# A change to a kernel

A Trainium2 kernel in raw Bass. Each change is traced through the code before it is run; then its result is given, and at the end why.

## The inputs

From the reference program:

~~~python
kernel_name = 'mk_seq_postln_d1_jaxref_r8_8e675a'
~~~

The reference program's inputs, by name, type and shape:

~~~text
L0_attn_x: float32 [4, 512, 256]
L0_attn_Wq: float32 [256, 256]
L0_attn_bq: float32 [256]
L0_attn_Wk: float32 [256, 256]
L0_attn_bk: float32 [256]
L0_attn_Wv: float32 [256, 256]
L0_attn_bv: float32 [256]
L0_attn_Wo: float32 [256, 256]
L0_attn_bo: float32 [256]
L0_ffn_w_gate: float32 [256, 8]
L0_ffn_w_gate_up: float32 [8, 256, 256]
L0_ffn_w_down: float32 [8, 128, 256]
L0_ffn_w_sh_gate_up: float32 [256, 1024]
L0_ffn_w_sh_down: float32 [512, 256]
~~~

## The kernel

This version passes the check below. Parts that the changes do not touch are left out, as marked.

~~~python
from contextlib import ExitStack
import numpy as np
import concourse.bass as bass
from concourse import mybir
F32 = mybir.dt.float32
F32R = mybir.dt.float32r
BF16 = mybir.dt.bfloat16
I32 = mybir.dt.int32
U32 = mybir.dt.uint32
ALU = mybir.AluOpType
ACT = mybir.ActivationFunctionType
AX = mybir.AxisListType
P = 128
NB, SEQ, D = 4, 512, 256
KD = D // P
NH, DH = 16, 16
HB = P // DH
NE, TOPK, IM, IS = 8, 2, 128, 512
CS = IS // P
TB = SEQ // P
T = NB * TB
TOK = NB * SEQ
NT = -(-((TOK * TOPK + NE * (P - 1)) // P) // 4) * 4
# ... lines 24 to 26 left out
AW = KD * 2 * D + KD * D + KD * D
WKV, WQ, WO = 0, KD * 2 * D, KD * 2 * D + KD * D
SH_GU = 0
SH_DN = SH_GU + KD * 2 * IS
EX = SH_DN + CS * D
EX_W = KD * 2 * IM + D
FW = EX + NE * EX_W
CHUNK = 512
NCH = FW // CHUNK
TAG = 2
HEAT = 12
DT = D + TAG
UNIT = 2
EARLY_B = 2
AHEAD = 2
RING = 4
# ... lines 43 to 46 left out
C_ID, C_BLK = 0, P
# ... lines 48 to 56 left out
def build(nc, xT, x, watt, batt, bq, wffn, wgate, consts, out):
# ... lines 58 to 60 left out
    with ctx:
# ... lines 62 to 69 left out
        one_f = sb("one_f", [P, P], F32R)
        b_row = sb("b_row", [P, 3 * D], F32R)
        bq_sb = sb("bq_sb", [P, KD])
        wg_sb = sb("wg_sb", [P, KD, NE])
        wa_hi = sb("wa_hi", [P, AW], F32R)
        wa_lo = sb("wa_lo", [P, AW], F32R)
# ... lines 76 to 81 left out
        x1 = sb("x1", [P, T, DT])
# ... lines 83 to 89 left out
        ot_hi = sb("ot_hi", [P, KD, SEQ], F32R)
        ot_lo = sb("ot_lo", [P, KD, SEQ], F32R)
# ... lines 92 to 120 left out
        dst = sb("dst", [P, NT], U32)
# ... lines 122 to 125 left out
        diag = stage[:, :, :].rearrange("p a (t n) -> p (a t) n", n=P).rearrange("p (t j) n -> p t j n", j=TOPK)
        sg, hf = xt_raw[:, 0], xt_raw[:, 1]
        hh_hi = xt_hi[:, :, :, :].rearrange("p a k n -> p (a k) n")
        hh_lo = xt_lo[:, :, :, :].rearrange("p a k n -> p (a k) n")
        def hh(b):
            if b % 2 == 0:
                return hh_hi, hh_lo
# ... lines 133 to 140 stand in the diff
            return o.rearrange("p (n i j d) -> p n i j d", n=1, i=UNIT, j=TOPK, d=D)
        free = [homes(k_sb[:, :, :].rearrange("p t d -> p (t d)")),
                homes(v_sb[:, :, :, :].rearrange("p t k n -> p (t k n)")[:, 0:TB * D]),
# ... lines 144 to 147 left out
        pair = [free[n % n_pair][:, 0] for n in range(T // UNIT)]
        ident = cst[:, C_ID:C_ID + P]
        blk = cst[:, C_BLK:C_BLK + P]
# ... lines 151 to 156 stand in the diff
        def x1t_bank(b, m):
            return bank[(4, 6)[m]] if b == NB - 1 else bank[2 + m]
        names = """
            heat_ready b_cleared ones_ready bf_ready bias_in bias_ready cst_in small_in
            watt_in0 watt_in0b watt_in1 watt_in2 kvw_split qw_split ow_split
            xt_half_in xt_in0 xt_in1 xhi_half_out xlo_half_out xhi_ready xlo_first xlo_ready
            res_in0 res_in1 res_in2 res_in3 stage_in0 stage_in1 wf_split fill_made spare_in
            kv_mm kv_out q_mm q_out kvp_mm kvm_out num_mm o_out ot_mm ot_hi_out ot_lo_out
            y_mm r_out st_out mom_out nw_out nw_last_out x1_out
# ... lines 166 to 168 left out
            sgu_mm sg_out sh_out shh_out shl_out sdn_mm sres_out
            dst_out xt_e_mm xe_hi_out xe_lo_out egu_mm eg_out eh_out
            eht_mm he_hi_out he_lo_out ey_mm ey_out
            diag_out acc_out bn_out ln_out ln_last_out fin_out fin_last_out stored
            dve_chain pool_chain""".split()
        S = {n: sem(n) for n in names}
        xg_in = [sem(f"xg_in{u}") for u in range(RING)]
        ey_st = [sem(f"ey_st{u}") for u in range(RING)]
        pair_in = [sem(f"pair_in{n}") for n in range(T // UNIT)]
        xt_in = [S["xt_in0"], S["xt_in1"]]
        stage_in = [S["stage_in0"], S["stage_in1"]]
        def rstd(g, link, h):
            va, y, m = nw[:, h, 0, :], nw[:, h, 1, :], nw[:, h, 3, :]
            link(g.tensor_scalar(va, mv[:, h, :, 1], EPS_LN, None, ALU.add),
# ... lines 183 to 187 left out
        def _(sp):
# ... lines 189 to 197 left out
            sp.dma_start(wa_raw[:, WQ:WO], watt[:, WQ:WO]).then_inc(S["watt_in1"], 16)
# ... lines 199 to 201 left out
            sp.dma_start(wa_raw[:, WO:AW], watt[:, WO:AW]).then_inc(S["watt_in2"], 16)
# ... lines 203 to 228 left out
            for e in range(NE):
                pad = sp.value_load(pad_row[0:1, e:e + 1], min_val=0, max_val=SPARE - P)
                sp.dma_start(x_scat[bass.ds(pad, P), :], fill[:, :]).then_inc(S["pads_in"], 16)
# ... lines 232 to 236 left out
            def load_tile(j, u):
                if j >= RING:
                    sp.wait_ge(S["xe_lo_out"], j - RING + 1)
                row = sp.value_load(row_i[0:1, RING - 1 + j:RING + j], min_val=0, max_val=SPARE)
                sp.dma_start(xg[:, u, :], x_scat[bass.ds(row, P), :]).then_inc(xg_in[u], 16)
            for j in range(NT):
                load_tile(j, j % RING)
            for u in range(RING):
                sp.wait_ge(ey_st[u], 16 * (NT // RING))
            for n in range(T // UNIT):
                if n >= n_pair:
                    sp.wait_ge(S["acc_out"], UNIT * (n - n_pair + 1))
# ... lines 249 to 251 left out
            for n in range(T // UNIT):
                done = (n + 1) * UNIT - (T - TB)
                if done <= 0:
                    sp.wait_ge(S["fin_out"], (n + 1) * UNIT)
                else:
                    sp.wait_ge(S["fin_last_out"], done)
                b, t = divmod(n * UNIT, TB)
                sp.dma_start(out[b].rearrange("(t p) d -> p t d", p=P)[:, t:t + UNIT, :],
                             x1[:, n * UNIT:(n + 1) * UNIT, 0:D]).then_inc(S["stored"], 16)
            sp.wait_ge(S["stored"], 16 * (T // UNIT))
        @block.tensor
        def _(pe):
            mm = nc.tensor.matmul
            def split3(o, w_hi, w_lo, m_hi, m_lo, start, stop, **more):
                mm(o, w_hi, m_hi, start=start, stop=False, **more)
                mm(o, w_hi, m_lo, start=False, stop=False, **more)
                return mm(o, w_lo, m_hi, start=False, stop=stop, **more)
            def proj_kv(b, t):
# ... lines 270 to 281 left out
                mm(o, one_f[:, :], b_row[:, 0:2 * D], start=False, stop=True).then_inc(S["kv_mm"], 1)
            def proj_q(b, ms=range(KD)):
                if b == 0:
                    pe.wait_ge(S["qw_split"], 2)
                for m in ms:
# ... lines 287 to 291 left out
                    for k in range(KD):
                        w = slice(WQ + k * D + m * P, WQ + k * D + (m + 1) * P)
                        last = split3(o, wa_hi[:, w], wa_lo[:, w], xt_hi[:, b % 2, k, :], xt_lo[:, b % 2, k, :],
                                      k == 0, k == KD - 1)
                    last.then_inc(S["q_mm"], 1)
            def k_t_v(b):
                pe.wait_ge(S["kv_out"], TB * (b + 1))
                if b >= 1:
                    pe.wait_ge(S["ot_hi_out"], KD * (b - 1) + 1)
                    pe.wait_ge(S["ot_lo_out"], KD * (b - 1) + 1)
                for m in range(KD):
                    o = bank[4][:, m * (P + 1):(m + 1) * (P + 1)]
                    for t in range(TB):
                        last = mm(o, k_sb[:, t, m * P:(m + 1) * P], v_sb[:, t, m, :],
                                  start=(t == 0), stop=(t == TB - 1))
                last.then_inc(S["kvp_mm"], 1)
            def attend(b, ts):
                pe.wait_ge(S["kvm_out"], b + 1)
                pe.wait_ge(S["q_out"], KD * (b + 1))
                for t in ts:
                    if t >= 2:
                        pe.wait_ge(S["o_out"], TB * b + t - 1)
                    elif b >= 1:
                        pe.wait_ge(S["r_out"], TB * b)
                    o = bank[5 + t % 2]
                    for m in range(KD):
                        last = mm(o[:, m * (P + HB):(m + 1) * (P + HB)], q_t[:, m, t * P:(t + 1) * P], kvm[:, m, :],
                                  start=True, stop=True)
                    last.then_inc(S["num_mm"], 1)
            def o_transposed(b):
                if b >= 1:
                    pe.wait_ge(S["ot_lo_out"], KD * b)
# ... lines 324 to 350 stand in the diff
                    pe.wait_ge(S["q_out"], KD * (b + 3))
                for t in range(TB):
                    for m in range(KD):
                        last = nc.tensor.transpose(x1t_bank(b, m)[:, t * P:(t + 1) * P],
                                                   x1[:, b * TB + t, m * P:(m + 1) * P], ident)
                last.then_inc(S["x1t_mm"], 1)
            def router(b):
                pe.wait_ge(S["x1f_out"], KD * (b + 1))
                pe.wait_ge(S["ot_lo_out"], KD * min(b + 2, NB))
                if b >= 1:
                    pe.wait_ge(S["lg_out"], b)
                for t in range(TB):
                    for k in range(KD):
                        last = mm(lg_bank[:, t * NE:(t + 1) * NE], x1_t[:, k, t * P:(t + 1) * P], wg_sb[:, k, :],
                                  start=(k == 0), stop=(k == KD - 1))
# ... lines 366 to 371 stand in the diff
                o = bank[4 if b < 2 else 5][:, 0:(TB + 1) * NE]
                h = hot_m[:, b * TB * NE:(b + 1) * TB * NE]
                mm(o[:, 0:TB * NE], tri[:, :], h, start=True, stop=False, skip_group_check=True)
                for s in range(1, TB + 1):
                    last = mm(o[:, s * NE:], ones[:, :], h[:, 0:(TB + 1 - s) * NE], start=False, stop=(s == TB),
                              skip_group_check=True)
                last.then_inc(S["rank_mm"], 1)
            def shared_gu(b, c, part=None):
                i = b * CS + c
# ... lines 381 to 383 left out
                if i >= 2:
                    pe.wait_ge(S["sh_out"], i - 1)
                for g in range(2) if part is None else (part,):
                    o = bank[2 * (i % 2) + g][:, :]
                    for k in range(KD):
                        w = slice(SH_GU + k * 2 * IS + g * IS + c * P, SH_GU + k * 2 * IS + g * IS + (c + 1) * P)
                        last = split3(o, wf_hi[:, w], wf_lo[:, w], x1t_hi[:, b, k, :], x1t_lo[:, b, k, :],
# ... lines 391 to 418 stand in the diff
                       wa_raw[:, WKV + k * 2 * D:WKV + (k + 1) * 2 * D], start=(k == 0), stop=False)
                def bias(t):
                    mm(first_bank[t][:, :], one_f[:, :], b_row[:, 0:2 * D], start=False, stop=True
                       ).then_inc(S["kv_mm"], 1)
                pe.wait_ge(S["xt_half_in"], 16)
                for k in range(KD):
                    pe.wait_ge(S["watt_in0" if k == 0 else "watt_in0b"], 16)
                    for t in range(TB // 2):
                        product(t, k)
                pe.wait_ge(xt_in[0], 16)
                for k in range(KD):
                    product(TB // 2, k)
                pe.wait_ge(S["ones_ready"], 2)
                pe.wait_ge(S["bias_ready"], 1)
                for t in range(TB // 2 + 1):
                    bias(t)
                for k in range(KD):
                    product(TB - 1, k)
                bias(TB - 1)
            pe.wait_ge(S["heat_ready"], 1)
            for _ in range(HEAT):
                mm(bank[7][:, :], heat[:, 0:P], heat[:, :], start=True, stop=True)
            first_kv()
            pe.wait_ge(S["xhi_ready"], 1)
# ... lines 443 to 449 stand in the diff
                more = b + 1 < NB
                k_t_v(b)
                if more:
# ... lines 453 to 499 left out
            shared_gu(2, 0)
            shared_dn(1, 0)
            shared_dn(1, 1)
# ... lines 503 to 509 stand in the diff
            def experts_of(q):
                word = pe.value_load(te_i[0:1, bass.ds(q, 1)], min_val=0, max_val=(1 << (E_BITS * WORD_TILES)) - 1)
                return [(word >> (E_BITS * n)) & (NE - 1) for n in range(WORD_TILES)]
            ex_hi, ex_lo = (o[:, EX:].rearrange("p (e n) -> p e n", e=NE) for o in (wf_hi, wf_lo))
            def e_gate_up(j, u, e):
                pe.wait_ge(S["xe_lo_out"], j + 1)
# ... lines 516 to 530 stand in the diff
            pe.wait_ge(S["wf_split"], 2 * NCH)
            expert0, expert1, expert2 = experts_of(0)[RING - 1:]
# ... lines 533 to 552 stand in the diff
            experts = experts_of(WORDS - 1)
            for s in range(NT - 2, NT + 1):
                if s + 1 < NT:
                    e_gate_up(s + 1, (s + 1) % RING, experts[s - NT + RING])
                if s < NT:
                    e_h_transposed(s, s % RING)
                e_down(s - 1, (s - 1) % RING, experts[s - NT + 2])
            pe.wait_ge(S["he_lo_out"], NT)
            for c in range(AHEAD, CS):
                shared_gu(2, c)
            for c in range(CS - 1):
                shared_gu(3, c)
            pe.wait_ge(S["ey_out"], NT)
            pe.wait_ge(S["diag_out"], TB * TOPK)
# ... lines 567 to 572 stand in the diff
        def _(act):
            copy, activation = nc.scalar.copy, nc.scalar.activation
            HS = SEQ // 2
# ... lines 576 to 584 left out
            def split_x_hi(b):
# ... lines 586 to 588 left out
                for k in range(KD):
                    last = copy(xt_hi[:, b % 2, k, :], xt_raw[:, b % 2, k, :])
                last.then_inc(S["xhi_ready"], 1)
            def kv_out(b, t):
# ... lines 593 to 595 left out
                o = first_bank[t] if b == 0 else bank[t % 2]
                activation(k_sb[:, t, :], o[:, 0:D], ACT.Relu, scale=cst[:, C_DEC + t:C_DEC + t + 1])
                copy(v_sb[:, t, :, 0:P], o[:, D:2 * D].rearrange("p (k n) -> p k n", k=KD)).then_inc(S["kv_out"], 1)
            def q_out(b, ms=range(KD)):
                for m in ms:
                    act.wait_ge(S["q_mm"], KD * b + m + 1)
                    if b >= 1:
# ... lines 603 to 612 stand in the diff
                    act.wait_ge(S["nw_last_out"], 1)
                else:
                    act.wait_ge(S["nw_out"], b + 1)
                for t in range(TB):
                    r = x1[:, b * TB + t, 0:D]
                    activation(r, r, ACT.Identity, scale=nw[:, b, 1, t:t + 1], bias=nw[:, b, 3, t:t + 1]
                               ).then_inc(S["x1_out"], 1)
            def x1f_out(b):
# ... lines 621 to 624 left out
                for m in range(KD):
                    copy(x1_t[:, m, :], x1t_bank(b, m)[:, :]).then_inc(S["x1f_out"], 1)
                act.wait_ge(S["x1f_out"], KD * (b + 1))
                for m in range(KD):
                    copy(x1t_hi[:, b, m, :], x1_t[:, m, :]).then_inc(S["x1hi_out"], 1)
            def shared_sg(b, c):
                i = b * CS + c
                act.wait_ge(S["sgu_mm"], i + 1)
                if i >= 2:
                    act.wait_ge(S["sh_out"], i - 1)
                activation(sg[:, i % 2, :], bank[2 * (i % 2)][:, :], ACT.Silu).then_inc(S["sg_out"], 1)
            def shared_hh(b, c):
                i = b * CS + c
                act.wait_ge(S["sh_out"], i + 1)
                if c == 0 and b == 1:
                    act.wait_ge(S["y_mm"], T)
                if c == 0 and b >= 2:
                    act.wait_ge(S["sdn_mm"], 2 * (b - 1))
                copy(hh(b)[0][:, c, :], hf[:, i % 2, :]).then_inc(S["shh_out"], 1)
            for h, (loaded, done) in enumerate(((S["xt_half_in"], S["xhi_half_out"]), (xt_in[0], S["xhi_ready"]))):
                n = slice(h * SEQ // 2, (h + 1) * SEQ // 2)
                act.wait_ge(loaded, 16)
                copy(xt_hi[:, 0, :, n], xt_raw[:, 0, :, n]).then_inc(done, 1)
# ... lines 648 to 655 left out
            for b in range(NB - 1):
# ... lines 657 to 666 left out
                else:
                    q_out(b + 1)
                    ot_hi_out(b)
# ... lines 670 to 676 left out
            ot_hi_out(NB - 1)
# ... lines 678 to 688 left out
            for c in range(1, CS):
# ... lines 690 to 693 left out
            activation(warm[:, 1:2], warm[:, 0:1], ACT.Silu)
            for c in range(AHEAD):
                shared_sg(2, c)
# ... lines 697 to 744 stand in the diff
                    e_h_hi(s, s % RING)
                e_y(s - 1, (s - 1) % RING, (s - 1) // RING)
            def apply_norm(b, t):
                act.wait_ge(S["ln_out"], b + 1)
                r = x1[:, b * TB + t, 0:D]
                activation(r, r, ACT.Identity, scale=nw[:, b, 1, t:t + 1], bias=nw[:, b, 3, t:t + 1]
                           ).then_inc(S["fin_out"], 1)
            for b, c in [(2, c) for c in range(AHEAD, CS)] + [(3, c) for c in range(CS)]:
                shared_sg(b, c)
                shared_hh(b, c)
            for b in range(NB - 1):
                for t in range(TB):
                    apply_norm(b, t)
        @block.vector
        def _(dve):
# ... lines 760 to 766 left out
            def split_w(at, n):
                raw = wa_raw[:, at:at + n]
                link(v.tensor_copy(wa_hi[:, at:at + n], raw))
                return v.tensor_tensor(wa_lo[:, at:at + n], raw, wa_hi[:, at:at + n].bitcast(F32), ALU.subtract)
# ... lines 771 to 776 left out
            v.memset(one_f[32:33, :].bitcast(F32), 1.0).then_inc(S["ones_ready"], 1)
            v.memset(ones[:, :], 1.0).then_inc(S["ones_ready"], 1)
            def split_first_x_lo(h, made, done):
                dve.wait_ge(made, 1)
                n = slice(h * SEQ // 2, (h + 1) * SEQ // 2)
                v.tensor_tensor(xt_lo[:, 0, :, n], xt_raw[:, 0, :, n], xt_hi[:, 0, :, n].bitcast(F32), ALU.subtract
                                ).then_inc(done, 1)
# ... lines 784 to 797 left out
            for k in range(KD):
                split_w(WO + k * D, D).then_inc(S["ow_split"], 1)
            dve.wait_ge(S["cst_in"], 16)
            v.tensor_copy(tri[:, :], cst[:, C_TRI:C_TRI + P]).then_inc(S["bf_ready"], 1)
            v.memset(cnt[:, 1, :], 1.0)
            link(v.tensor_scalar(base[:, 0, :], cst[:, C_IOTA:C_IOTA + NE], float(REG), None, ALU.mult))
            def kvm_out(b):
# ... lines 805 to 807 left out
                o = bank[4][:, 0:KD * (P + 1)].rearrange("p (m n) -> p m n", m=KD)
# ... lines 809 to 811 left out
            def o_out(b, t):
                dve.wait_ge(S["num_mm"], TB * b + t + 1)
                o = bank[5 + t % 2][:, 0:KD * (P + HB)].rearrange("p (k n) -> p k n", k=KD)
                zt = z[:, t % 2]
# ... lines 816 to 822 stand in the diff
            def ot_lo_out(b):
                if b >= 1:
                    dve.wait_ge(S["y_mm"], TB * b)
                for m in range(KD):
                    dve.wait_ge(S["ot_hi_out"], KD * b + m + 1)
                    v.tensor_tensor(ot_lo[:, m, :], bank[(4, 7)[m]][:, :], ot_hi[:, m, :].bitcast(F32),
                                    ALU.subtract).then_inc(S["ot_lo_out"], 1)
            def moments(b):
                dve.wait_ge(S[f"res_in{b}"], 16)
                def stats(t):
                    dve.wait_ge(S["r_out"], TB * b + t + 1)
                    v.bn_stats(stat[:, t, :], x1[:, b * TB + t, 0:D]).then_inc(S["st_out"], 1)
                for t in range(TB):
                    dve.wait_ge(S["y_mm"], TB * b + t + 1)
                    r = x1[:, b * TB + t, 0:D]
                    v.tensor_tensor(r, bank[5 + t % 2][:, 0:D], r, ALU.add).then_inc(S["r_out"], 1)
# ... lines 839 to 844 left out
            def top_two(b):
                dve.wait_ge(S["lg_mm"], b + 1)
                ts = slice(b * TB, (b + 1) * TB)
                v.tensor_copy(logit[:, ts, :], lg_bank.rearrange("p (t e) -> p t e", t=TB)
                              ).then_inc(S["lg_out"], 1)
                dve.wait_ge(S["lg_out"], b + 1)
                for t in range(b * TB, (b + 1) * TB):
                    link(v.max(top_v[:, t, :], logit[:, t, :]))
                    last = v.max_index(top_i[:, t, :], top_v[:, t, :], logit[:, t, :])
                link(last)
                link(v.tensor_copy(ix_f[:, ts, :], top_i[:, ts, 0:TOPK]))
                es = slice(b * TB * NE, (b + 1) * TB * NE)
                iota = cst[:, C_IOTA:C_IOTA + NE].unsqueeze(1).broadcast_to([P, TB, NE])
                for j in range(TOPK):
                    last = v.tensor_tensor(hot[:, j, es].rearrange("p (t e) -> p t e", t=TB), iota,
                                           ix_f[:, ts, j:j + 1].broadcast_to([P, TB, NE]), ALU.is_equal)
                link(last)
                v.tensor_tensor(hot_m[:, es], hot[:, 0, es], hot[:, 1, es], ALU.add).then_inc(S["hot_out"], 1)
                v.tensor_copy(x1[:, ts, D], cst[:, C_TOK + b * TB:C_TOK + (b + 1) * TB]).then_inc(S["tags_out"], 1)
                v.tensor_copy(x1[:, ts, D + 1], ix_f[:, ts, 0]).then_inc(S["tags_out"], 1)
            def shared_h(b, c):
                i = b * CS + c
                dve.wait_ge(S["sg_out"], i + 1)
                if i >= 2:
                    dve.wait_ge(S["shh_out"], i - 1)
                    dve.wait_ge(S["shl_out"], i - 1)
                v.tensor_tensor(hf[:, i % 2, :], bank[2 * (i % 2) + 1][:, :], sg[:, i % 2, :], ALU.mult
                                ).then_inc(S["sh_out"], 1)
            def shared_lo(b, c):
                i = b * CS + c
                dve.wait_ge(S["shh_out"], i + 1)
                m_hi, m_lo = hh(b)
                v.tensor_tensor(m_lo[:, c, :], hf[:, i % 2, :], m_hi[:, c, :].bitcast(F32), ALU.subtract
                                ).then_inc(S["shl_out"], 1)
            def shared_out(b, h):
                dve.wait_ge(S["sdn_mm"], 2 * b + h + 1)
                r = x1[:, b * TB + 2 * h:b * TB + 2 * h + 2, 0:D]
                if h == 0:
                    dve.wait_ge(S[f"scattered{b}"], 16 * TOPK * TB)
                if b >= EARLY_B:
                    dve.wait_ge(S["acc_out"], b * TB + 2 * h + 2)
                v.tensor_tensor(r, sum_bank(b, h)[:, :].rearrange("p (i d) -> p i d", i=2), r, ALU.add
                                ).then_inc(S["sres_out"], 1)
            def gap():
                v.tensor_tensor(wtmp[:, 0, :], top_v[:, :, 1], top_v[:, :, 0], ALU.subtract).then_inc(S["gap_out"], 1)
            def slots(b):
                dve.wait_ge(S["rank_mm"], b + 1)
                o = bank[4 if b < 2 else 5]
                ts, es = slice(b * TB, (b + 1) * TB), slice(b * TB * NE, (b + 1) * TB * NE)
                v.tensor_tensor(base[:, b + 1, :], o[:, TB * NE:(TB + 1) * NE], base[:, b, :], ALU.add)
                ins = v.tensor_tensor(pos[:, es].rearrange("p (t e) -> p t e", t=TB),
                                      o[:, 0:TB * NE].rearrange("p (t e) -> p t e", t=TB),
                                      base[:, b, :].unsqueeze(1).broadcast_to([P, TB, NE]), ALU.add)
# ... lines 898 to 901 left out
                link(v.tensor_reduce(slot_f[:, :, ts], hot[:, :, es].rearrange("p j (t e) -> p j t e", e=NE), AX.X, ALU.add))
                v.tensor_copy(slot[:, :, ts], slot_f[:, :, ts]).then_inc(S["slots_out"], 1)
            def tile_experts():
                c, ct = cnt, cnt_i
                v.tensor_copy(pad_row[:, :], base[:, NB, :]).then_inc(S["pads_out"], 1)
                link(v.tensor_tensor(c[:, 5, :], base[:, NB, :], base[:, 0, :], ALU.subtract))
                link(v.tensor_scalar(ct[:, 0, :], c[:, 5, :], float(P - 1), None, ALU.add))
                link(v.tensor_scalar(ct[:, 1, :], ct[:, 0, :], P.bit_length() - 1, None, ALU.logical_shift_right))
                link(v.tensor_copy(c[:, 0, :], ct[:, 1, :]))
                link(v.tensor_tensor_scan(c[:, 2, :], c[:, 1, :], c[:, 0, :], 0.0, ALU.mult, ALU.add))
# ... lines 912 to 914 left out
                link(v.tensor_tensor(te_n[:, :, :], te_c[:, :, :], c[:, 0, :].unsqueeze(1).broadcast_to([P, NTW, NE]),
                                     ALU.mult),
                     v.tensor_reduce(te_f[:, :], te_c[:, :, :], AX.X, ALU.add))
# ... lines 918 to 991 left out
            dve.wait_ge(S["wf_split"], 2 * NCH)
            for t in range(TB):
                for j in range(TOPK):
                    i = T - TB + t
                    v.tensor_scalar(diag[:, t, j, :], ident, w_top[:, j, i:i + 1], None, ALU.mult
                                    ).then_inc(S["diag_out"], 1)
            def e_x_lo(j, u):
# ... lines 999 to 1032 stand in the diff
                for j in reversed(range(TOPK)):
                    for i in range(n * UNIT, (n + 1) * UNIT):
                        r = x1[:, i, 0:D]
                        ins = v.scalar_tensor_tensor(r, pair[n][:, i % UNIT, j, :], w_top[:, j, i:i + 1], r,
                                                     ALU.mult, ALU.add)
                        if j == 0:
                            ins.then_inc(S["acc_out"], 1)
                    if j:
                        link(ins)
            def last_sum(t):
                return sum_bank(NB - 1, t // 2)[:, (t % 2) * D:(t % 2 + 1) * D]
            def last_moments(b, ts):
                for t in ts:
                    r = x1[:, b * TB + t, 0:D]
                    if b < EARLY_B:
                        dve.wait_ge(S["acc_out"], b * TB + t + 1)
# ... lines 1049 to 1062 stand in the diff
                shared_h(b, c)
                shared_lo(b, c)
            for c in range(AHEAD, CS):
                h_and_lo(2, c)
# ... lines 1067 to 1073 left out
            last_moments(0, range(TB))
# ... lines 1075 to 1078 left out
            shared_h(3, 3)
            combine(5)
            shared_lo(3, 3)
            last_moments(1, range(TB))
# ... lines 1083 to 1091 stand in the diff
            g = nc.gpsimd
            g.memset(fill[:, 0:D], 0.0).then_inc(S["pool_chain"], 1)
            g.memset(power[:, :, :], -0.5).then_inc(S["pool_chain"], 1)
            pool.wait_ge(S["cst_in"], 16)
# ... lines 1096 to 1104 left out
            def x1_norm(b):
                pool.wait_ge(S["mom_out"], TB * (b + 1))
                rstd(g, link, slice(b, b + 1)).then_inc(S["nw_last_out" if b == NB - 1 else "nw_out"], 1)
            def split_x_lo(b):
                pool.wait_ge(S["xhi_ready"], b + 1)
                for k in range(KD):
                    last = g.tensor_tensor(xt_lo[:, b % 2, k, :], xt_raw[:, b % 2, k, :],
                                           xt_hi[:, b % 2, k, :].bitcast(F32), ALU.subtract)
                last.then_inc(S["xlo_ready"], 1)
            def split_chunk(i):
                pool.wait_ge(stage_in[i % 2], 16 * (i // 2 + 1))
                c = slice(i * CHUNK, (i + 1) * CHUNK)
                g.tensor_copy(wf_hi[:, c], stage[:, i % 2, :]).then_inc(S["wf_split"], 1)
                pool.wait_ge(S["wf_split"], 2 * i + 1)
                g.tensor_tensor(wf_lo[:, c], stage[:, i % 2, :], wf_hi[:, c].bitcast(F32), ALU.subtract
                                ).then_inc(S["wf_split"], 1)
            def x1_lo(b):
                pool.wait_ge(S["x1hi_out"], KD * (b + 1))
                for m in range(KD):
                    g.tensor_tensor(x1t_lo[:, b, m, :], x1_t[:, m, :], x1t_hi[:, b, m, :].bitcast(F32),
                                    ALU.subtract).then_inc(S["x1lo_out"], 1)
            def scatter(b, part):
                if part == 0:
                    pool.wait_ge(S["slots_out"], b + 1)
                    pool.wait_ge(S["tags_out"], 2 * (b + 1))
                    pool.wait_ge(S["x1_out"], TB * (b + 1))
                half = TB // 2
                first = b * TB + part * half
                for t in range(first, first + half):
                    for j in range(TOPK):
                        pool.indirect_dma_start(out=x_scat,
                                                out_offset=bass.IndirectOffsetOnAxis(ap=slot[:, j, t:t + 1], axis=0),
# ... lines 1137 to 1162 stand in the diff
            landed(1, 0)
            scatter(1, 1)
            landed(1, 1)
            scatter(2, 0)
            landed(2, 0)
            scatter(2, 1)
            landed(2, 1)
            scatter(3, 0)
            scatter(3, 1)
            x1_lo(NB - 1)
            def send(j, u):
                pool.wait_ge(S["ey_out"], j + 1)
                pool.wait_ge(S["dst_out"], j + 1)
                pool.indirect_dma_start(out=y_scat, out_offset=bass.IndirectOffsetOnAxis(ap=dst[:, j:j + 1], axis=0),
                                        in_=ey[:, u, :], in_offset=None,
                                        bounds_check=2 * TOK - 1, oob_is_err=False).then_inc(ey_st[u], 16)
            for j in range(NT):
                send(j, j % RING)
            for b in range(NB - 1):
# ... lines 1182 to 1190 stand in the diff
def constants():
    p = np.arange(P)
    c = np.zeros((P, NC_), np.float32)
# ... lines 1194 to 1233 left out
~~~

## The check

Each version is built for the chip and then run in the instruction-level simulator with its race detector on. The run must end, and the outputs must be finite and agree with the reference within bounds. A version can fail by a data race, a semaphore race, a deadlock, NaN or inf, wrong values, a read of memory that it has not written, or a refusal by the build. The simulator fills memory that was never written with NaN and refuses most reads of bytes that still belong to an earlier tile.

## Change 1, to the kernel above

~~~diff
--- before.py
+++ after.py
@@ -133,8 +133,11 @@
             return tuple(w[:, :].rearrange("p (c n) -> p c n", c=CS) for w in (wa_hi, wa_lo))
         xg = o_sb
         ey = x1_t[:, :, :].rearrange("p k (a n) -> p (k a) n", a=2)
-        xe_hi, xe_lo = (o[:, 0, :].rearrange("p (a k n) -> p a k n", a=2, k=KD) for o in (ot_hi, ot_lo))
-        he_hi, he_lo = (o[:, 1, 0:2 * IM].rearrange("p (a n) -> p a n", a=2) for o in (ot_hi, ot_lo))
+        xe_hi, xe_lo = (o[:, :, :].rearrange("p k (a n) -> p (k a) n", a=TB // 2).rearrange(
+            "p a (k n) -> p a k n", k=KD) for o in (ot_hi, ot_lo))
+        he_hi, he_lo = (b_row[:, n * 2 * IM:(n + 1) * 2 * IM].rearrange("p (a n) -> p a n", a=2) for n in range(2))
+        def xe_bank(u):
+            return bank[(4, 7, 3, 6)[u]][:, 0:KD * P]
         eg = q_t[:, 0, 0:2 * IM].rearrange("p (a n) -> p a n", a=2)
         eh = q_t[:, 1, 0:2 * IM].rearrange("p (a n) -> p a n", a=2)
         def homes(o):
@@ -151,6 +154,7 @@
         headm = cst[:, C_HEAD:C_HEAD + HB]
         bank = [ctx.enter_context(nc.psum_tensor(f"bank{i}", [P, 512], F32)) for i in range(8)]
         lg_bank = bank[7][:, 0:TB * NE]
+        h_bank, y_bank = bank[2], bank[5]
         def sum_bank(b, h):
             return bank[(4, 7)[h]] if b == NB - 1 else bank[5 + h]
         first_bank = [bank[n] for n in (0, 1, 4, 5)]
@@ -324,27 +328,38 @@
                 if b >= 2:
                     pe.wait_ge(S["lg_out"], b - 1)
                     pe.wait_ge(S["base_out"], b - 1)
-                for t in range(TB):
-                    pe.wait_ge(S["o_out"], TB * b + t + 1)
-                    for m in range(KD):
+                for m in range(KD):
+                    for t in range(TB):
+                        if m == 0:
+                            pe.wait_ge(S["o_out"], TB * b + t + 1)
                         last = nc.tensor.transpose(bank[(4, 7)[m]][:, t * P:(t + 1) * P],
                                                    o_sb[:, t, m * P:(m + 1) * P], ident)
-                last.then_inc(S["ot_mm"], 1)
+                    last.then_inc(S["ot_mm"], 1)
             def proj_o(b):
-                pe.wait_ge(S["ot_hi_out"], KD * (b + 1))
-                pe.wait_ge(S["ot_lo_out"], KD * (b + 1))
+                def home(t):
+                    return bank[5 + t % 2][:, 0:D]
+                def bias(t):
+                    mm(home(t), one_f[:, :], b_row[:, 2 * D:3 * D], start=True, stop=False)
+                def product(t, k):
+                    c = slice(t * P, (t + 1) * P)
+                    w = slice(WO + k * D, WO + (k + 1) * D)
+                    return split3(home(t), ot_hi[:, k, c], ot_lo[:, k, c], wa_hi[:, w], wa_lo[:, w], False, k == KD - 1)
+                bias(0)
+                bias(1)
                 if b == 0:
                     pe.wait_ge(S["ow_split"], 2)
-                for t in range(TB):
-                    if t >= 2:
-                        pe.wait_ge(S["r_out"], TB * b + t - 1)
-                    o = bank[5 + t % 2][:, 0:D]
-                    mm(o, one_f[:, :], b_row[:, 2 * D:3 * D], start=True, stop=False)
-                    for k in range(KD):
-                        c = slice(t * P, (t + 1) * P)
-                        w = slice(WO + k * D, WO + (k + 1) * D)
-                        last = split3(o, ot_hi[:, k, c], ot_lo[:, k, c], wa_hi[:, w], wa_lo[:, w], False, k == KD - 1)
-                    last.then_inc(S["y_mm"], 1)
+                for k in range(KD):
+                    pe.wait_ge(S["ot_hi_out"], KD * b + k + 1)
+                    pe.wait_ge(S["ot_lo_out"], KD * b + k + 1)
+                    for t in (0, 1):
+                        last = product(t, k)
+                        if k == KD - 1:
+                            last.then_inc(S["y_mm"], 1)
+                for t in (2, 3):
+                    pe.wait_ge(S["r_out"], TB * b + t - 1)
+                    bias(t)
+                    product(t, 0)
+                    product(t, 1).then_inc(S["y_mm"], 1)
             def x1_transposed(b):
                 pe.wait_ge(S["x1_out"], TB * (b + 1))
                 if b < NB - 2:
@@ -366,6 +381,8 @@
                 last.then_inc(S["lg_mm"], 1)
             def ranks(b):
                 pe.wait_ge(S["hot_out"], b + 1)
+                if b == 0:
+                    pe.wait_ge(S["bf_ready"], 1)
                 if b >= 2:
                     pe.wait_ge(S["r_out"], T)
                     pe.wait_ge(S["base_out"], b)
@@ -391,28 +408,30 @@
                                       k == 0, k == KD - 1)
                 if part != 0:
                     last.then_inc(S["sgu_mm"], 1)
-            def last_rows(o, t):
+            def last_rows(t):
                 i = T - TB + t
+                o = sum_bank(NB - 1, t // 2)[:, (t % 2) * D:(t % 2 + 1) * D]
                 pe.wait_ge(pair_in[i // UNIT], 16)
                 for j in range(TOPK):
-                    mm(o, diag[:, t, j, :], pair[i // UNIT][:, i % UNIT, j, :], start=(j == 0), stop=False)
-                mm(o, ident, x1[:, i, 0:D], start=False, stop=False)
+                    mm(o, diag[:, t, j, :], pair[i // UNIT][:, i % UNIT, j, :], start=(j == 0 and t % 2 == 0),
+                       stop=False, skip_group_check=True)
+                mm(o, ident, x1[:, i, 0:D], start=False, stop=False, skip_group_check=True)
             def shared_dn(b, h):
-                pe.wait_ge(S["shh_out"], CS * (b + 1))
-                pe.wait_ge(S["shl_out"], CS * (b + 1))
+                if h == 0:
+                    pe.wait_ge(S["shh_out"], CS * (b + 1))
+                    pe.wait_ge(S["shl_out"], CS * (b + 1))
                 if b in (1, 2):
                     pe.wait_ge(S["sres_out"], 2 * (b - 1) + h + 1)
                 m_hi, m_lo = hh(b)
                 for t in (2 * h, 2 * h + 1):
                     o = sum_bank(b, h)[:, (t % 2) * D:(t % 2 + 1) * D]
-                    if b == NB - 1:
-                        last_rows(o, t)
                     for c in range(CS):
                         w = slice(SH_DN + c * D, SH_DN + (c + 1) * D)
                         n = slice(t * P, (t + 1) * P)
                         last = split3(o, m_hi[:, c, n], m_lo[:, c, n], wf_hi[:, w], wf_lo[:, w],
-                                      c == 0 and b < NB - 1, c == CS - 1)
-                last.then_inc(S["sdn_mm"], 1)
+                                      c == 0 and b < NB - 1, c == CS - 1, skip_group_check=b == NB - 1)
+                    if b == NB - 1 or t % 2:
+                        last.then_inc(S["sdn_mm"], 1)
             def first_kv():
                 def product(t, k):
                     mm(first_bank[t][:, :], xt_raw[:, 0, k, t * P:(t + 1) * P],
@@ -443,7 +462,6 @@
             pe.wait_ge(S["xlo_half_out"], 1)
             pe.wait_ge(S["xlo_first"], 1)
             proj_q(0)
-            pe.wait_ge(S["bf_ready"], 1)
             pe.wait_ge(S["cst_in"], 16)
             pe.wait_ge(S["small_in"], 32)
             for b in range(NB):
@@ -503,7 +521,7 @@
             shared_gu(2, 1)
             def e_transposed(j, u, rounds):
                 pe.wait_ge(xg_in[u], 16 * rounds)
-                o = bank[(4, 7)[u % 2]]
+                o = xe_bank(u)
                 for k in range(KD):
                     last = nc.tensor.transpose(o[:, k * P:(k + 1) * P], xg[:, u, k * P:(k + 1) * P], ident)
                 last.then_inc(S["xt_e_mm"], 1)
@@ -516,15 +534,19 @@
                 o = bank[u % 2][:, 0:2 * IM]
                 for k in range(KD):
                     n = slice(k * 2 * IM, (k + 1) * 2 * IM)
-                    last = split3(o, xe_hi[:, u % 2, k, :], xe_lo[:, u % 2, k, :], ex_hi[:, bass.ds(e, 1), n],
+                    last = split3(o, xe_hi[:, u, k, :], xe_lo[:, u, k, :], ex_hi[:, bass.ds(e, 1), n],
                                   ex_lo[:, bass.ds(e, 1), n], k == 0, k == KD - 1)
                 last.then_inc(S["egu_mm"], 1)
             def e_h_transposed(j, u):
                 pe.wait_ge(S["eh_out"], j + 1)
-                nc.tensor.transpose(bank[2 + u % 2][:, 0:P], eh[:, u % 2, :], ident).then_inc(S["eht_mm"], 1)
+                if j >= 1:
+                    pe.wait_ge(S["he_lo_out"], j)
+                nc.tensor.transpose(h_bank[:, 0:P], eh[:, u % 2, :], ident).then_inc(S["eht_mm"], 1)
             def e_down(j, u, e):
                 pe.wait_ge(S["he_lo_out"], j + 1)
-                split3(bank[5 + u % 2][:, 0:D], he_hi[:, u % 2, :], he_lo[:, u % 2, :],
+                if j >= 1:
+                    pe.wait_ge(S["ey_out"], j)
+                split3(y_bank[:, 0:D], he_hi[:, u % 2, :], he_lo[:, u % 2, :],
                        ex_hi[:, bass.ds(e, 1), KD * 2 * IM:], ex_lo[:, bass.ds(e, 1), KD * 2 * IM:],
                        True, True).then_inc(S["ey_mm"], 1)
             pe.wait_ge(S["te_out"], 1)
@@ -533,20 +555,22 @@
             e_transposed(0, 0, 1)
             e_transposed(1, 1, 1)
             pe.wait_ge(S["sh_out"], EARLY_B * CS + AHEAD)
+            e_transposed(2, 2, 1)
             e_gate_up(0, 0, expert0)
-            e_transposed(2, 2, 1)
+            pe.wait_ge(S["sres_out"], EARLY_B * 2)
+            e_transposed(3, 3, 1)
             e_gate_up(1, 1, expert1)
             e_h_transposed(0, 0)
-            e_transposed(3, 3, 1)
+            e_transposed(4, 0, 2)
             e_gate_up(2, 2, expert2)
             e_h_transposed(1, 1)
-            pe.wait_ge(S["sres_out"], EARLY_B * 2)
             e_down(0, 0, expert0)
             for i in range(NT // RING - 1):
                 experts = experts_of(i + 1)
                 for v in range(RING):
                     s = i * RING + (v + 2)
-                    e_transposed(s + 2, v, i + 2)
+                    if s + 3 < NT:
+                        e_transposed(s + 3, (v + 1) % RING, i + 2 + (v + 1) // RING)
                     e_gate_up(s + 1, (v + 3) % RING, experts[v + 2])
                     e_h_transposed(s, (v + 2) % RING)
                     e_down(s - 1, (v + 1) % RING, experts[v])
@@ -567,6 +591,8 @@
             shared_dn(2, 0)
             shared_gu(3, CS - 1)
             shared_dn(2, 1)
+            for t in range(TB):
+                last_rows(t)
             shared_dn(3, 0)
             shared_dn(3, 1)
         @block.scalar
@@ -603,10 +629,10 @@
                         act.wait_ge(S["num_mm"], TB * b)
                     activation(q_t[:, m, :], bank[2 + m][:, :], ACT.Relu, bias=bq_sb[:, m:m + 1]).then_inc(S["q_out"], 1)
             def ot_hi_out(b):
-                act.wait_ge(S["ot_mm"], b + 1)
                 if b >= 1:
                     act.wait_ge(S["y_mm"], TB * b)
                 for m in range(KD):
+                    act.wait_ge(S["ot_mm"], KD * b + m + 1)
                     copy(ot_hi[:, m, :], bank[(4, 7)[m]][:, :]).then_inc(S["ot_hi_out"], 1)
             def x1_apply(b):
                 if b == NB - 1:
@@ -697,48 +723,47 @@
                 shared_hh(2, c)
             def e_x_hi(j, u):
                 act.wait_ge(S["xt_e_mm"], j + 1)
-                copy(xe_hi[:, u % 2, :, :], bank[(4, 7)[u % 2]][:, 0:KD * P].rearrange("p (k n) -> p k n", k=KD)
+                copy(xe_hi[:, u, :, :], xe_bank(u).rearrange("p (k n) -> p k n", k=KD)
                      ).then_inc(S["xe_hi_out"], 1)
             def e_silu(j, u):
                 act.wait_ge(S["egu_mm"], j + 1)
                 activation(eg[:, u % 2, :], bank[u % 2][:, 0:IM], ACT.Silu).then_inc(S["eg_out"], 1)
             def e_h_hi(j, u):
                 act.wait_ge(S["eht_mm"], j + 1)
-                copy(he_hi[:, u % 2, :], bank[2 + u % 2][:, 0:P]).then_inc(S["he_hi_out"], 1)
+                copy(he_hi[:, u % 2, :], h_bank[:, 0:P]).then_inc(S["he_hi_out"], 1)
             def e_y(j, u, rounds):
                 act.wait_ge(S["ey_mm"], j + 1)
                 if rounds is not None:
                     act.wait_ge(ey_st[u], 16 * rounds)
-                copy(ey[:, u, :], bank[5 + u % 2][:, 0:D]).then_inc(S["ey_out"], 1)
+                copy(ey[:, u, :], y_bank[:, 0:D]).then_inc(S["ey_out"], 1)
             act.wait_ge(S["y_mm"], T)
             act.wait_ge(S["lg_mm"], NB)
             act.wait_ge(S["num_mm"], T)
             e_x_hi(0, 0)
             e_x_hi(1, 1)
+            e_x_hi(2, 2)
             e_silu(0, 0)
-            e_x_hi(2, 2)
+            e_x_hi(3, 3)
             e_silu(1, 1)
             e_h_hi(0, 0)
-            e_x_hi(3, 3)
+            e_x_hi(4, 0)
             e_silu(2, 2)
             e_h_hi(1, 1)
             act.wait_ge(S["x1lo_out"], KD * NB)
             e_y(0, 0, None)
             for s in range(2, 2 + RING - 1):
-                e_x_hi(s + 2, (s + 2) % RING)
+                e_x_hi(s + 3, (s + 3) % RING)
                 e_silu(s + 1, (s + 1) % RING)
                 e_h_hi(s, s % RING)
                 e_y(s - 1, s - 1, None)
             with act.Fori(0, NT // RING - 2) as i:
                 for v in range(RING):
                     s = i * RING + (v + RING + 1)
-                    e_x_hi(s + 2, (v + 3) % RING)
+                    e_x_hi(s + 3, v)
                     e_silu(s + 1, (v + 2) % RING)
                     e_h_hi(s, (v + 1) % RING)
                     e_y(s - 1, v, i + 1)
             for s in range(NT - 3, NT + 1):
-                if s + 2 < NT:
-                    e_x_hi(s + 2, (s + 2) % RING)
                 if s + 1 < NT:
                     e_silu(s + 1, (s + 1) % RING)
                 if s < NT:
@@ -816,7 +841,7 @@
                 link(v.tensor_scalar(zt, o[:, :, P:P + HB], cst[:, C_EPS + t:C_EPS + t + 1], None, ALU.add))
                 link(v.reciprocal(zt, zt))
                 if t == 0 and b >= 1:
-                    dve.wait_ge(S["ot_mm"], b)
+                    dve.wait_ge(S["ot_mm"], KD * b)
                 v.tensor_tensor(o_sb[:, t, 0:D].rearrange("p (k h e) -> p k h e", k=KD, h=HB),
                                 o[:, :, 0:P].rearrange("p k (h e) -> p k h e", h=HB),
                                 zt.unsqueeze(3).broadcast_to([P, KD, HB, DH]), ALU.mult).then_inc(S["o_out"], 1)
@@ -999,34 +1024,37 @@
                 dve.wait_ge(S["xe_hi_out"], j + 1)
                 v.scalar_tensor_tensor(dst[:, bass.ds(j, 1)], xg[:, u, D + 1:DT], te_f[:, bass.ds(j + (RING - 1), 1)],
                                        xg[:, u, D:D + 1], ALU.not_equal, ALU.add).then_inc(S["dst_out"], 1)
-                v.tensor_tensor(xe_lo[:, u % 2, :, :],
-                                bank[(4, 7)[u % 2]][:, 0:KD * P].rearrange("p (k n) -> p k n", k=KD),
-                                xe_hi[:, u % 2, :, :].bitcast(F32), ALU.subtract).then_inc(S["xe_lo_out"], 1)
+                v.tensor_tensor(xe_lo[:, u, :, :], xe_bank(u).rearrange("p (k n) -> p k n", k=KD),
+                                xe_hi[:, u, :, :].bitcast(F32), ALU.subtract).then_inc(S["xe_lo_out"], 1)
             def e_h(j, u):
                 dve.wait_ge(S["eg_out"], j + 1)
                 v.tensor_tensor(eh[:, u % 2, :], bank[u % 2][:, IM:2 * IM], eg[:, u % 2, :], ALU.mult
                                 ).then_inc(S["eh_out"], 1)
             def e_h_lo(j, u):
                 dve.wait_ge(S["he_hi_out"], j + 1)
-                v.tensor_tensor(he_lo[:, u % 2, :], bank[2 + u % 2][:, 0:P], he_hi[:, u % 2, :].bitcast(F32),
+                v.tensor_tensor(he_lo[:, u % 2, :], h_bank[:, 0:P], he_hi[:, u % 2, :].bitcast(F32),
                                 ALU.subtract).then_inc(S["he_lo_out"], 1)
             e_x_lo(0, 0)
             e_x_lo(1, 1)
+            e_x_lo(2, 2)
             e_h(0, 0)
-            e_x_lo(2, 2)
+            e_x_lo(3, 3)
             e_h(1, 1)
             e_h_lo(0, 0)
-            e_x_lo(3, 3)
+            e_x_lo(4, 0)
             e_h(2, 2)
             e_h_lo(1, 1)
-            with dve.Fori(0, NT // RING - 1) as i:
+            with dve.Fori(0, NT // RING - 2) as i:
                 for w in range(RING):
                     s = i * RING + (w + 2)
-                    e_x_lo(s + 2, w)
+                    e_x_lo(s + 3, (w + 1) % RING)
                     e_h(s + 1, (w + 3) % RING)
                     e_h_lo(s, (w + 2) % RING)
-            e_h(NT - 1, (NT - 1) % RING)
-            for s in (NT - 2, NT - 1):
+            for s in range(NT - RING - 2, NT):
+                if s + 3 < NT:
+                    e_x_lo(s + 3, (s + 3) % RING)
+                if s + 1 < NT:
+                    e_h(s + 1, (s + 1) % RING)
                 e_h_lo(s, s % RING)
             def combine(n):
                 dve.wait_ge(pair_in[n], 16)
@@ -1049,14 +1077,14 @@
                     elif b < NB - 1:
                         dve.wait_ge(S["sres_out"], 2 * b + t // 2 + 1)
                     else:
-                        dve.wait_ge(S["sdn_mm"], 2 * b + t // 2 + 1)
+                        dve.wait_ge(S["sdn_mm"], 2 * b + t + 1)
                         r = last_sum(t)
                     last = v.bn_stats(stat_end[:, b, t, :], r)
                 link(last)
                 for t in ts:
                     v.bn_aggr(mv[:, b, t, :], stat_end[:, b, t, :]).then_inc(S["bn_out"], 1)
             def apply_norm(b, t):
-                dve.wait_ge(S["ln_last_out"], t // 2 + 1)
+                dve.wait_ge(S["ln_last_out"], max(t, 1))
                 v.tensor_scalar(x1[:, b * TB + t, 0:D], last_sum(t), mv[:, b, t, 0:1], nw[:, b, 1, t:t + 1],
                                 ALU.subtract, ALU.mult).then_inc(S["fin_last_out"], 1)
             def h_and_lo(b, c):
@@ -1083,9 +1111,12 @@
             shared_out(2, 0)
             shared_out(2, 1)
             last_moments(2, range(TB))
-            for h in range(TB // 2):
-                last_moments(3, range(2 * h, 2 * h + 2))
-            for t in range(TB):
+            last_moments(3, range(0, 2))
+            last_moments(3, range(2, 3))
+            for t in range(0, 2):
+                apply_norm(NB - 1, t)
+            last_moments(3, range(3, 4))
+            for t in range(2, TB):
                 apply_norm(NB - 1, t)
         @block.gpsimd
         def _(pool):
@@ -1137,26 +1168,27 @@
                                                 in_=x1[:, t, :], in_offset=None).then_inc(S[f"scattered{b}"], 16)
             def landed(b, part):
                 pool.wait_ge(S[f"scattered{b}"], 16 * TOPK * (TB // 2) * (part + 1))
-            per = -(-NCH // (NB - 1))
             split_x_lo(1)
-            done = 0
-            for b in range(NB - 1):
-                for n in range(per):
-                    if b == 2 and n == 4:
-                        scatter(0, 0)
-                        x1_lo(b - 1)
-                        x1_norm(2)
-                    split_chunk(done)
-                    done += 1
-                    if b == 2 and n == 4:
-                        scatter(0, 1)
-                    if n == 1 and b + 2 < NB:
-                        split_x_lo(b + 2)
-                    if n == 5 and b == 0:
-                        x1_norm(0)
-                    if n == 3 and b == 1:
-                        x1_lo(b - 1)
-                        x1_norm(1)
+            for i in range(0, 4):
+                split_chunk(i)
+            split_x_lo(2)
+            for i in range(4, 7):
+                split_chunk(i)
+            x1_norm(0)
+            for i in range(7, 11):
+                split_chunk(i)
+            split_x_lo(3)
+            for i in range(11, 13):
+                split_chunk(i)
+            x1_lo(0)
+            x1_norm(1)
+            for i in range(13, NCH):
+                split_chunk(i)
+            scatter(0, 0)
+            x1_lo(1)
+            x1_norm(2)
+            scatter(0, 1)
+            landed(0, 1)
             scatter(1, 0)
             x1_lo(NB - 2)
             x1_norm(3)
@@ -1182,9 +1214,8 @@
                 pool.wait_ge(S["bn_out"], (b + 1) * TB)
                 rstd(g, link, slice(b, b + 1)).then_inc(S["ln_out"], 1)
             b = NB - 1
-            for h in range(TB // 2):
-                ts = slice(2 * h, 2 * h + 2)
-                pool.wait_ge(S["bn_out"], b * TB + 2 * h + 2)
+            for ts in (slice(0, 2), slice(2, 3), slice(3, 4)):
+                pool.wait_ge(S["bn_out"], b * TB + ts.stop)
                 link(g.tensor_scalar(nw[:, b, 0, ts], mv[:, b, ts, 1], EPS_LN, None, ALU.add))
                 g.tensor_tensor(nw[:, b, 1, ts], nw[:, b, 0, ts], power[:, b, ts], ALU.pow
                                 ).then_inc(S["ln_last_out"], 1)
~~~

### Trace

1. Hunks in order.
 - Buffers: `xe_hi/xe_lo` become four slots over all of `ot_hi/ot_lo`. `he_hi/he_lo` move to `b_row`. `xe_bank(u)` is bank 4, 7, 3, 6; `h_bank` is bank 2 and `y_bank` bank 5.
 - `o_transposed`: m outermost, `ot_mm` raised per m. `proj_o`: early biases, k outermost for t 0 and 1.
 - `ranks`: takes the `bf_ready` wait, which is removed after `proj_q(0)`.
 - `last_rows`: computes its own bank, starts only at even t, runs before `shared_dn(3, 0)`.
 - `shared_dn`: shh/shl waits only at h 0; for b 3, `sdn_mm` is raised per t.
 - Expert stages on PE, ACT and DVE: transposes run three tiles ahead; new waits guard the single h and y banks.
 - `ot_mm` waits scaled by KD. `last_moments`, `apply_norm` and the Pool norm tail are regrouped as (0,1), (2), (3).
 - Pool: split/scatter order written out, plus `landed(0, 1)`.

2. Sizes. NT = 40, NCH = 9216/512 = 18. `ot_hi` is [P, 2, 512]; splitting 512 into 2 × 256 gives k stride 512 and a stride 256, so `(k a)` merges to 4 slots of 256, each 2 × 128. `b_row` is 768 wide; he_hi takes 0:256 and he_lo 256:512. These were the kv bias columns. The first `e_h_hi` waits for `eht_mm`, raised on PE after all kv projections, and matmuls complete in program order. The proj_o bias columns 512:768 are untouched.

3. Do the new xe slots overwrite live `ot` data? ACT waits `y_mm` T before `e_x_hi(0, 0)`, so proj_o(3) has read everything, and DVE writes `xe_lo` only after `xe_hi_out`. Closed by `act.wait_ge(S["y_mm"], T)`.

4. Is bank 3 free for `e_transposed(2, 2, 1)`? shared_gu(2,1) has i = 9 and uses banks 2 and 3. PE waits `sh_out` 2·4+2 = 10 first, so both reads are over. Bank 6 for tile 3: `sum_bank(1, 1)` is bank 6, read by the fourth `sres_out`, and `sres_out` 4 is awaited just before. The same wait covers bank 5 for `e_down(0)`.

5. Slot reuse. T4 writes bank 4 after `e_gate_up(1)` waited `xe_lo_out` 2, so tile 0 is read. In general T(s+3) follows GU(s), which waited s+1. ACT `e_x_hi(s + 3)` overwrites the slot of s-1 after `e_silu(s)` saw `egu_mm` s+1. DVE follows through `xe_hi_out`. `h_bank` for tile s waits `he_lo_out` s; `y_bank` for tile s-1 waits `ey_out` s-1. he slot s%2 is rewritten only after H(s), which follows D(s-2) on PE.

6. Loop ends.
 - PE: s = 2..37, T(s+3) with u = (v+1)%4 and rounds i+2+(v+1)//4. For i=0, v=0: tile 5, u 1, round 2. For v=3: tile 8, u 0, round 3. Last: tile 39.
 - ACT: static 2..4, Fori 8 trips 5..36, where (s+3)%4 = v and the last x_hi is 39, then 37..40.
 - DVE: Fori 8 trips 2..33, then 34..39, with x_lo up to 39.
 All three agree.

7. Does the prologue deadlock? PE: T0 T1 T2 GU0 T3 GU1 H0 T4 GU2 H1 D0. ACT: x0 x1 x2 s0 x3 s1 h0 x4 s2 h1 y0. DVE: x0 x1 x2 e0 x3 e1 h0 x4 e2 h1. T4 needs tile 4's load, which waits `xe_lo_out` 1. H1 needs he_lo 1, and h0 comes before it everywhere. No cycle.

8. `ot_mm`. ACT waits KD*b+m+1 and DVE waits KD*b, both consistent. Any wait in the omitted SP lines is unseen. Each m fills its own bank, so ACT reading bank 4 while PE fills bank 7 is clean.

9. `proj_o`. The early biases write banks 5 and 6; `o_transposed` had waited for every `o_out` of b, so the num reads are over. The two open groups sit in different banks. t 2 waits `r_out` 4b+1 and t 3 waits 4b+2. The surrounding call order for b is partly omitted.

10. `last_rows`. t 0 starts bank 4 and clears the bits of the whole bank; t 1 finds bits clear in columns 256:512 and overwrites. t 2 does the same for bank 7. Later products use start False and add. Values hold; `skip_group_check` is on all of them. The h 1 waits dropped from `shared_dn` are monotonic on PE after h 0.

11. Final sums. After b 0..2, `sdn_mm` is 6. For b 3 the line `if b == NB - 1 or t % 2:` raises 7, 8, 9, 10 for t 0..3. t 0 and t 1 both live in bank 4 (columns 0:256 and 256:512), t 2 and t 3 in bank 7. DVE now runs `dve.wait_ge(S["sdn_mm"], 2 * b + t + 1)`, which is 7 for t 0, then `bn_stats` on bank 4 columns 0:256.
 What keeps PE out of bank 4 then? After raising 7, PE issues twelve split3 matmuls of t 1 into bank 4 columns 256:512, with no wait in between. Nothing orders them against the DVE read. The page "PSUM — Partial Sum Buffer" says a TensorE write and a VectorE read in one bank and quadrant collide even on disjoint columns. The old count of 2*b + t//2 + 1 covered both halves.

12. Is the overlap only theoretical? Before this DVE has shared_out(2,1) and four stats of b 2, while PE still has four `last_rows` with three fp32 products each and the twelve products of t 0. DVE is likely parked on 7 and reads as soon as t 1's matmuls start. The same occurs at 9: DVE reads bank 7 columns 0:256 for t 2 while PE writes t 3. `apply_norm` of t 0 and 1 reads bank 4 after t 1's moments waited 8, so that part is ordered.

13. Norm tail. `ln_last_out` rises 1, 2, 3; waits `max(t, 1)` give 1, 1, 2, 3. Pool waits `bn_out` 14, 15, 16. DVE applies t 0 and 1 needing only 14, so no cycle.

14. Pool order. Chunks 0..17 are each split once, and split_x_lo 1, 2, 3 and x1_norm 0..3 remain. `landed(0, 1)` waits 16·2·2·2 = 128 after both scatters of b 0, which is reachable. The SP stage load order is omitted, so whether the later `x1_norm(0)` can block it is not shown.

15. Weighing. The expert pipeline, slots and counts hold. The fault on the printed lines is the bank 4 (then bank 7) access: DVE `bn_stats` of an even t against PE's unfinished odd t in the same bank, unordered. Only a checker comparing bytes alone would let it through. The forecast is a data race as a PSUM bank conflict.

Verdict before the run: it fails with a data race (chance of passing: 30 in 100).

### Result

The version failed with a data race.

~~~text
PsumBankConflict: PSUM bank conflict (core 0): DVE READ(bank4) and the earlier PE WRITE(bank4) both use PSUM bank 4, partitions 0-31, and nothing orders them: the earlier instruction is PE instruction #1300 and engine DVE is only synchronized with PE instructions through #1288.
Prior Instruction I-4002 :  PE Matmult out=[dt.float32@bank4_set+256:[[512, 128], [1, 256]]] in=[dt.float32r@wf_hi_set+2816:[[9216, 128], [1, 256]], dt.float32r@wa_lo_set+1664:[[2048, 128], [1, 128]]] start_tensor_calc=False stop_tensor_calc=True tile_size=(128, 128) tile_position=(0, 0)  update:S[sdn_mm]++1
Current Instruction I-5223 : DVE BNStats wait:S[sdn_mm]>=7 out=[dt.float32@stat_end_set+72:[[96, 128], [1, 6]]] in=[dt.float32@bank4_set:[[512, 128], [1, 256]]] 
~~~

## Trying a fix

Step 11 found it: `BNStats` for t 0 passes at `sdn_mm` 7, while PE #1300, t 1's last product, still writes bank 4 from column 256. Bank 7 repeats it at 9. Waiting for each pair's second count, 8 or 10, orders both banks without moving rows.

~~~diff
--- before.py
+++ after.py
@@ -1078,5 +1078,5 @@
                         dve.wait_ge(S["sres_out"], 2 * b + t // 2 + 1)
                     else:
-                        dve.wait_ge(S["sdn_mm"], 2 * b + t + 1)
+                        dve.wait_ge(S["sdn_mm"], 2 * b + 2 * (t // 2) + 2)
                         r = last_sum(t)
                     last = v.bn_stats(stat_end[:, b, t, :], r)
~~~

The waits become 8, 8, 10, 10, so every `bn_stats` follows the last PE write to its bank, and `apply_norm` follows in DVE order. Counts 8 and 10 are still raised, and PE awaits nothing from these statistics, so no cycle arises. The three norm groups stay, though t 2's statistics no longer start before t 3's sum is done. The remaining risk is a fault in the regrouped tail; it is small. Chance of passing: 93 in 100.

The patched version passed the check.

The run confirms that waiting for 8 and 10 orders the reads of banks 4 and 7; the patched version was not run on a chip. It cures the fault where a pair shares a bank. It gives up starting the statistics of t 0 and t 2 while the odd t is still being summed, so counts 7 and 9 release nothing by themselves. The three norm groups stay, untested alone.

## Why change 1 failed

The PSUM page of the Trainium skill decides the case: a TensorE write and a VectorE read in one bank and quadrant conflict even at disjoint columns, so order is owed per bank and quadrant, not per column range. Before the change, `sdn_mm` rose once per h, after both t of the bank, and the old wait `2 * b + t // 2 + 1` met that increment. A chip would be harmed if the accesses overlap: the page reports `PSUM_COLLISION` and wrong read data.

The trace in hindsight. The forecast was right. Step 11 decided it, by setting the per-t increments against the two t that share bank 4. Step 12's timing, "likely parked on 7", is an estimate that the message does not need, since it reports missing order. Step 12's second pair, t 2 read beside t 3 written in bank 7, follows from the same lines but is not named by the message; the patched version orders it too. Steps 8, 9 and 14 left doubts on omitted lines; the patch does not touch those parts, and the passing run raised nothing there.

To carry over. When a semaphore increment shared by two PSUM results is split into one per result, check whether both results share a bank and a 32-partition quadrant: a VectorE or ScalarE read of the finished half that nothing orders against TensorE's writes of the other half is a conflict, even at disjoint columns.
